# A change to a kernel

A Trainium2 kernel in raw Bass. Each change is traced through the code before it is run; then its result is given, and at the end why.

## The inputs

From the reference program:

~~~python
kernel_name = 'mk_gnn_resnorm_d1_gnn_r8_1375a5'
_drawn_inputs = setup_inputs
def setup_inputs(seed: int=0):
    np.random.seed(seed)
    _w = jnp.asarray
    def _rec_inputs():
        import jax
        import jax.numpy as jnp
        _gk = jax.random.key(seed)
        x = -0.000202 + 1 * jax.random.normal(jax.random.fold_in(_gk, 1), (6250, 128), jnp.float32)
        _s = jax.random.randint(jax.random.fold_in(_gk, 2), (50000,), 0, 6250, jnp.int32)
        _d = jax.random.randint(jax.random.fold_in(_gk, 3), (50000,), 0, 6250, jnp.int32)
        _loop = jnp.arange(6250, dtype=jnp.int32)
        src = jnp.concatenate([_s, _d, _loop])
        dst = jnp.concatenate([_d, _s, _loop])
        _o = jnp.argsort(dst, stable=True)
        src = src[_o]
        dst = dst[_o]
        edge_type_40 = jax.random.randint(jax.random.fold_in(_gk, 13), (106250,), 0, 40, jnp.int32)
        return (x, src, dst, edge_type_40)
    x, src, dst, edge_type_40 = _rec_inputs()
    def _L0_gnn_setup():
        import jax, jax.numpy as jnp
        import numpy as np
        N, E, D, R = (6250, 200000, 128, 40)
        DIFFUSION_STEPS = 1
        key = jax.random.key(seed)
        ks = jax.random.split(key, 8)
        return {'h': jax.random.normal(ks[0], (N, D), dtype=jnp.float32), 'rFeatures': jax.random.normal(ks[1], (R, D), dtype=jnp.float32), 'relation_weights': jax.random.normal(ks[2], (R, D, D), dtype=jnp.float32) * (1.0 / np.sqrt(D)), 'loop_weight': jax.random.normal(ks[3], (D, D), dtype=jnp.float32) * (1.0 / np.sqrt(D)), 'norm': jax.random.uniform(ks[4], (N, 1), dtype=jnp.float32), 'edge_src': jax.random.randint(ks[5], (E,), 0, N, dtype=jnp.int32), 'edge_dst': jax.random.randint(ks[6], (E,), 0, N, dtype=jnp.int32), 'edge_type': jax.random.randint(ks[7], (E,), 0, R, dtype=jnp.int32)}
    _L0_gnn_all = _L0_gnn_setup()
    _L0_gnn_in = {k: v for k, v in _L0_gnn_all.items() if k in ('rFeatures', 'relation_weights', 'loop_weight')}
    del _L0_gnn_all
    return {'x': x, 'src': src, 'dst': dst, 'edge_type_40': edge_type_40, 'L0_gnn_rFeatures': _L0_gnn_in['rFeatures'], 'L0_gnn_relation_weights': _L0_gnn_in['relation_weights'], 'L0_gnn_loop_weight': _L0_gnn_in['loop_weight']}
def setup_inputs(seed=0):
    import zlib
    import numpy as np
    out = dict(_drawn_inputs(seed))
    spreads = {}
    factors = {}
    for name, (base, spread) in spreads.items():
        noise = np.random.default_rng([zlib.crc32(name.encode()), seed]).standard_normal(out[name].shape)
        drawn = base * np.exp(spread * noise) if base else spread * noise
        out[name] = jnp.asarray(drawn.astype(out[name].dtype))
    for name, factor in factors.items():
        out[name] = (out[name] * factor).astype(out[name].dtype)
    return out
~~~

## The kernel

This version passes the check below. Parts that the changes do not touch are left out, as marked.

~~~python
from contextlib import ExitStack
import concourse.bass as bass
from concourse import mybir
ALU = mybir.AluOpType
AX = mybir.AxisListType
F32 = mybir.dt.float32
BF16 = mybir.dt.bfloat16
FP16 = mybir.dt.float16
I32 = mybir.dt.int32
F32R = mybir.dt.float32r
P = 128
N, E, D, R = 6250, 106250, 128, 40
EPS = 1e-05
BANK = 512
BLOCK = P
BLOCKS = -(-N // BLOCK)
LAST_ROWS = N - (BLOCKS - 1) * BLOCK
TPB = 17
TILES = BLOCKS * TPB
FULL = E // P
REST = E - FULL * P
assert TILES * P >= E
WIN = 12
COLS = R + 1
SEGS = 4
SEG = BLOCK + WIN
# ... lines 27 to 29 left out
POS = 20
POS_LOAD = 4
ROW_LOAD = 16
ROUND_SHIFT = 10
ROUND_MULT = -(-(1 << ROUND_SHIFT) // SEGS)
assert all(b * ROUND_MULT >> ROUND_SHIFT == b // SEGS for b in range(BLOCKS + 1))
HOTS = 8
HALF = 8
HALVES = [range(0, HALF), range(HALF, TPB)]
BANKS = 6
assert AHEAD >= BANKS and HOTS > AHEAD
# ... lines 41 to 53 stand in the diff
CHECKS = 7
CLEARS = range(0, 1), range(1, 2)
USED = -(-E // P)
RAW = 2 * TPB
GROUPS = -(-TPB // 2)
HIGH_AHEAD = 4
LOW_AHEAD = 3
LAST = BLOCKS - 1
# ... lines 62 to 68 stand in the diff
STAGE = 4
STAGES = X_ROWS // STAGE + 1
assert X_ROWS % STAGE == 0
STAGE_AT = {0: (1, 4, 7, 10, 13, 16), 1: (2, 5, 8, 11, 14)}
STAGED_FIRST = 2
G_NODES = 448
G_CHUNKS = BLOCKS * BLOCK // G_NODES
G_RELS = 4
G_GROUPS = R // G_RELS
G_SETUP = 2
G_STEPS = 3 + R + 3 * G_CHUNKS
# ... lines 80 to 95 stand in the diff
LAST_USER = {user: USERS[n - BANKS] for n, user in enumerate(USERS) if n >= BANKS}
def bank_of(t):
    return BANK_OF["tile", t]
def build(nc, x, src_main, src_by_tile, src_rest, dst_main, dst_rest, type_main, type_rest, r_features, relation_w, loop_w, out):
    with ExitStack() as ctx:
        x_parts = nc.dram_tensor("x_parts", [N, PARTS * D], F32, kind="Internal").ap()
        def sb(name, shape, dt):
            return ctx.enter_context(nc.sbuf_tensor(name, shape, dt))
# ... lines 104 to 108 left out
        loop = sb("loop", [P, D], F32)
        ident = sb("ident", [P, P], F32)
        ones = sb("ones", [P, P], F32)
# ... lines 112 to 118 left out
        ring = sb("ring", [P, COLS, SEGS * SEG], F32)
        def pieces(flat):
            at = 0
# ... lines 122 to 131 left out
        head, head_next, head_seg, head_off, head_gap, blk_i, rounds, pos_2d = (
            piece(POS)[0:BLOCKS].bitcast(I32) for _ in range(8))
        after = piece(TILES)
        iota_i = piece(R * WIN).bitcast(I32)
        zeros = sb("zeros", [P, COLS, WIN], F32)
        worst = sb("worst", [P, CHECKS], F32)
# ... lines 138 to 141 left out
        g_agg, g_cnt = piece(BLOCKS * BLOCK), piece(BLOCKS * BLOCK)
# ... lines 143 to 146 left out
        rows = sb("rows", [P, TPB, PARTS, D], F32R)
        x_in = sb("x_in", [P, 2, STAGE, D], F32)
        x_out = sb("x_out", [P, 2, STAGE, PARTS, D], F32R)
        by_row = x_out.rearrange("p h n c d -> p (h n) c d")
        by_row_src = x_in[0:1].rearrange("o h n d -> o (h n) d").bitcast(I32)
# ... lines 152 to 166 stand in the diff
        y_sum = sb("y_sum", [P, 1], F32)
        y_mid = sb("y_mid", [P, D], F32)
        rstd = sb("rstd", [P, 1], F32)
        out_sb = sb("out_sb", [P, D], F32)
# ... lines 171 to 187 stand in the diff
        first_src_loaded = sem("first_src_loaded")
        src_loaded = sem("src_loaded")
        heads_loaded = sem("heads_loaded")
        w_loaded = sem("w_loaded")
        loop_loaded = sem("loop_loaded")
        loop_done = sem("loop_done")
# ... lines 194 to 217 left out
        g_step = sem("g_step")
        g_parts = sem("g_parts")
        gather_issued = sem("gather_issued")
        by_row_src_loaded = [sem(f"by_row_src_loaded{j}") for j in range(len(BY_ROW))]
        by_row_landed = [sem(f"by_row_landed{j}") for j in range(len(BY_ROW))]
# ... lines 223 to 226 left out
        copied = sem("copied")
        added = sem("added")
        merged = sem("merged")
        cleared = sem("cleared")
        sums_done = sem("sums_done")
        agg_ready = sem("agg_ready")
        fin_done = sem("fin_done")
        fin_copied = sem("fin_copied")
        ln = sem("ln")
# ... lines 236 to 239 left out
        def at_least(eng, s, v):
            if not isinstance(v, int) or v > 0:
                eng.wait_ge(s, v)
        def known(i, low):
            return not isinstance(i, int) or i >= low
        def known_less(i, high):
            return not isinstance(i, int) or i < high
        def seg_start(eng, block):
            if isinstance(block, int):
                return block % SEGS * SEG
            return eng.snap((block % SEGS) * SEG, min_val=0, max_val=(SEGS - 1) * SEG)
        def clear_ring(copy, segs):
            for s in segs:
                copy(ring[:, :, s * SEG:s * SEG + WIN], zeros[:])
                ins = copy(ring[:, :, s * SEG + BLOCK:(s + 1) * SEG], zeros[:])
            ins.then_inc(ring_zero, 1)
        def tiles_of(i):
            return min(TPB, USED - i * TPB) if isinstance(i, int) else TPB
# ... lines 258 to 266 left out
        def stage_rows(n):
            if n == STAGES - 1:
                return X_LEFT, 1, x[P * X_ROWS:N, :], x_parts[P * X_ROWS:N, :]
            at = slice(n * STAGE, (n + 1) * STAGE)
# ... lines 271 to 274 left out
        def pair_rows(i, j):
            n = min(2 * j + 2, tiles_of(i)) - 2 * j
            at = slice(2 * j, 2 * j + n)
# ... lines 278 to 282 left out
        def window(eng, regs, i, k):
            if k % POS_LOAD == 0:
                n = min(POS_LOAD, TPB - k)
                at = i * POS + k
                eng.load(regs[k:k + n], pos[0:1, at:at + n] if isinstance(i, int) else pos[0:1, bass.ds(at, n)])
            return eng.snap(regs[k], min_val=0, max_val=SEGS * SEG - WIN)
        def path(eng, in_order, in_general):
            eng.wait_ge(path_known, 1)
# ... lines 291 to 296 left out
        def g_tiles(tile):
            def loop_on(eng):
                tile(0)
                with eng.Fori(1, TILES) as t:
                    tile(t)
            return loop_on
        def column(t):
            return slice(t, t + 1) if isinstance(t, int) else bass.ds(t, 1)
# ... lines 305 to 315 stand in the diff
            sp.dma_start(src[:, 0:TPB], src_main[:, 0:TPB]).then_inc(first_src_loaded, 16)
            for t, main in ((dst, dst_main), (typ, type_main)):
# ... lines 318 to 323 left out
            def stage_load(n):
                p, rows_each, of, _ = stage_rows(n)
                to = x_in[0:p, n % 2, 0:rows_each]
                sp.dma_start(to if rows_each > 1 else to.rearrange("p n d -> p (n d)"), of).then_inc(stage_loaded[n % 2], 16)
            def stage_store(n):
                p, rows_each, _, to = stage_rows(n)
                of = x_out[0:p, n % 2, 0:rows_each].bitcast(F32)
# ... lines 331 to 335 left out
            sp.dma_start(loop[:], loop_w).then_inc(loop_loaded, 16)
            sp.dma_start(x_blk[:], x[0:P, :]).then_inc(x_blk_loaded, 16)
            sp.wait_ge(const_done, 1)
            sp.dma_start(w[0:R, R, :], r_features).then_inc(w_loaded, 16)
# ... lines 340 to 342 left out
            for r in range(FREE_W, R, W_LOAD):
                sp.dma_start(w[:, r:r + W_LOAD, :], w_v[:, r:r + W_LOAD]).then_inc(w_loaded, 16)
            sp.wait_ge(pos_ready, 16)
            for r in range(0, FREE_W, W_LOAD):
                sp.dma_start(w[:, r:r + W_LOAD, :], w_v[:, r:r + W_LOAD]).then_inc(w_loaded, 16)
            sp.wait_ge(src_loaded, 2 * 16)
            def in_order():
# ... lines 350 to 357 left out
                index = [sp.alloc_register(f"sp_row{n}") for n in range(ROW_LOAD)]
# ... lines 359 to 371 left out
            def load_by_row_src(j):
                t = BY_ROW[j]
                of = src_by_tile[t:t + 1, :] if t < FULL else src_rest.rearrange("p o -> o p")
# ... lines 375 to 382 left out
        def _(pool):
# ... lines 384 to 424 left out
            def g_gather():
                pool.indirect_dma_start(g_rows, None, x, bass.IndirectOffsetOnAxis(ap=g_src[:], axis=0)).then_inc(
                    g_gathered, 16)
            def in_general():
                for k in range(TPB):
                    pool.wait_ge(gathered[k], 16)
                pool.wait_ge(g_step, G_SETUP)
# ... lines 432 to 442 left out
        def _(act):
# ... lines 444 to 453 left out
            def stage_high_part(n):
# ... lines 455 to 457 left out
                p, rows_each, _, _ = stage_rows(n)
                nc.scalar.copy(x_out[0:p, n % 2, 0:rows_each, 0], x_in[0:p, n % 2, 0:rows_each]).then_inc(stage_high, 1)
            def high(i, j):
                at, whole = pair_rows(i, j)
                for k in range(at.start, at.stop):
# ... lines 463 to 469 stand in the diff
                    if tiles and k < tiles_of(i):
                        t = i * TPB + k
                        if k % 2 == 0:
                            ahead, j = pair_ahead(i, k, HIGH_AHEAD)
                            if isinstance(ahead, int) and ahead < PLAIN_BLOCKS:
                                high(ahead, j)
# ... lines 476 to 483 stand in the diff
                        act.wait_ge(tile_done, t + 1)
# ... lines 485 to 514 stand in the diff
                            act.dma_start(x_blk[0:nxt.shape[0], :], nxt).then_inc(x_blk_loaded, 16)
                        if k == 12:
                            act.wait_ge(ln, c * LN_STEPS + 7)
                            nc.scalar.sqrt(var_root[:], var_eps[:]).then_inc(rooted, 1)
                        if k == 16:
# ... lines 520 to 525 stand in the diff
                nc.scalar.copy(fin_sb[:], ps).then_inc(fin_copied, 1)
# ... lines 527 to 541 stand in the diff
            def root_of_degree(c):
                act.wait_ge(ln, c * LN_STEPS + 1)
                nc.scalar.sqrt(deg_root[:], deg[:]).then_inc(rooted, 1)
            def next_x(c):
                n = min(P, N - (c + 1) * P)
                act.wait_ge(ln, c * LN_STEPS + 4)
                act.dma_start(x_blk[0:n, :], x[(c + 1) * P:(c + 1) * P + n, :]).then_inc(x_blk_loaded, 16)
            def root_and_store(c):
                n = min(P, N - c * P)
                act.wait_ge(ln, c * LN_STEPS + 7)
                nc.scalar.sqrt(var_root[:], var_eps[:]).then_inc(rooted, 1)
# ... lines 553 to 577 stand in the diff
                    stage_high_part(n)
                for j in range(HIGH_AHEAD):
                    high(0, j)
                run(act, step)
                drain()
            path(act, in_order, in_general)
            act.wait_ge(stored, BLOCKS * 16)
        @block.vector
        def _(dve):
            done = [0]
            def chain(ins):
                done[0] += 1
                ins.then_inc(meta, 1)
                dve.wait_ge(meta, done[0])
            nc.vector.memset(zeros[:], 0.0).then_inc(zeros_done, 1)
            nc.vector.memset(hot_type[:, :, R:], 0.0).then_inc(types_padded, 1)
# ... lines 594 to 602 left out
            for b in range(2):
                c = slice(b * half, (b + 1) * half)
                ins = nc.vector.tensor_tensor(rel_f[:, c], dst_f[:, c], lo_ps[b][:, 0:half], ALU.subtract)
# ... lines 606 to 616 left out
            tiles = slice(0, TPB)
            nc.vector.tensor_scalar(head_seg[:, tiles], head[:, tiles], 7, None, ALU.arith_shift_right)
            nc.vector.tensor_scalar(head_off[:, tiles], head[:, tiles], BLOCK - 1, None, ALU.bitwise_and)
            chain(nc.vector.tensor_tensor(head_gap[:, tiles], head_next[:, tiles], head[:, tiles], ALU.subtract))
            nc.vector.tensor_reduce(worst[0:BLOCKS, 2:3], head_gap[:, tiles], AX.X, ALU.max)
            nc.vector.tensor_copy(worst[0:1, 3:4], head[0:1, 0:1])
            chain(nc.vector.tensor_tensor(rounds[:, tiles], head_seg[:, tiles], blk_i[:, tiles], ALU.subtract))
            nc.vector.tensor_reduce(worst[0:BLOCKS, 4:5], rounds[:, tiles], AX.X, ALU.max)
            nc.vector.tensor_reduce(worst[0:BLOCKS, 5:6], rounds[:, tiles], AX.X, ALU.min)
            chain(nc.vector.tensor_reduce(worst[0:BLOCKS, 6:7], rounds[:, SAFE:TPB], AX.X, ALU.min))
            for n, (op, limit) in enumerate(((ALU.is_lt, 0), (ALU.is_gt, 0), (ALU.is_gt, WIN - 1), (ALU.is_gt, WIN - 1),
                                             (ALU.is_gt, 1), (ALU.is_lt, -1), (ALU.is_lt, 0))):
                ins = nc.vector.tensor_scalar(broken[:, n:n + 1], worst[:, n:n + 1], float(limit), None, op)
            ins.then_inc(broken_done, 1)
            dve.wait_ge(broken_summed, 1)
            chain(nc.vector.reduce_sum(broken_sum[:], broken_ps, AX.X))
            nc.vector.tensor_copy(general[0:1, 0:1], broken_sum[:]).then_inc(path_known, 1)
            nc.vector.scalar_tensor_tensor(out=head_off[:, tiles], in0=head_seg[:, tiles], scalar=float(SEG),
                                           in1=head_off[:, tiles], op0=ALU.mult, op1=ALU.add)
            chain(nc.vector.tensor_scalar(rounds[:, tiles], head_seg[:, tiles], float(ROUND_MULT), None, ALU.mult))
            chain(nc.vector.tensor_scalar(rounds[:, tiles], rounds[:, tiles], ROUND_SHIFT, None, ALU.arith_shift_right))
            nc.vector.scalar_tensor_tensor(out=pos_2d[:, tiles], in0=rounds[:, tiles], scalar=-float(SEGS * SEG),
                                           in1=head_off[:, tiles], op0=ALU.mult, op1=ALU.add).then_inc(pos_done, 1)
            dve.wait_ge(const_done, 2)
            dve.wait_ge(loop_loaded, 16)
            nc.vector.tensor_tensor(loop[:], loop[:], ident[:], ALU.add).then_inc(loop_done, 1)
            regs = [dve.alloc_register(f"dve_pos{k}") for k in range(TPB)]
            def stage_low_part(n):
                dve.wait_ge(stage_high, n + 1)
                p, rows_each, _, _ = stage_rows(n)
# ... lines 647 to 649 left out
            def low(i, j):
                at, whole = pair_rows(i, j)
                dve.wait_ge(high_done, i * GROUPS + j + 1)
                nc.vector.tensor_tensor(rows[:, at, 1], whole, rows[:, at, 0].bitcast(F32), ALU.subtract).then_inc(low_done, 1)
# ... lines 654 to 656 left out
            def one_hot_types(i, h):
                ks, t = HALVES[h], i * TPB + HALVES[h][0]
                n = len(ks)
                ts = slice(t, t + n) if isinstance(t, int) else bass.ds(t, n)
                at = slice(ks[0], ks[0] + n)
                nc.vector.tensor_tensor(
                    hot_node[:, at], iota[:, 0:WIN].unsqueeze(1).to_broadcast([P, n, WIN]),
                    rel_f[:, ts].unsqueeze(2).to_broadcast([P, n, WIN]), ALU.is_equal)
# ... lines 665 to 677 stand in the diff
                if k == 7:
                    dve.wait_ge(ln, c * LN_STEPS + 2)
                    if ps is not fin_sb:
                        dve.wait_ge(fin_done, c + 1)
                    nc.vector.tensor_scalar(h_sb[0:n], ps[0:n, 0:D], norm[0:n], 0.0, ALU.mult, ALU.max).then_inc(ln, 1)
                if k == 8:
                    dve.wait_ge(ln, c * LN_STEPS + 3)
                    dve.wait_ge(x_blk_loaded, (c + 1) * 16)
                    nc.vector.tensor_tensor(y_sb[:], h_sb[:], x_blk[:], ALU.add).then_inc(ln, 1)
                if k == 9:
                    dve.wait_ge(ln, c * LN_STEPS + 4)
                    nc.vector.reduce_sum(y_sum[:], y_sb[:], AX.X).then_inc(ln, 1)
                if k == 10:
                    dve.wait_ge(ln, c * LN_STEPS + 5)
                    nc.vector.tensor_scalar(y_mid[:], y_sb[:], float(D), y_sum[:], ALU.mult, ALU.subtract).then_inc(ln, 1)
                if k == 11:
                    dve.wait_ge(ln, c * LN_STEPS + 6)
                    nc.vector.tensor_tensor_reduce(out=h_sb[:], in0=y_mid[:], in1=y_mid[:], scale=1.0 / D ** 3, scalar=EPS,
                                                   op0=ALU.mult, op1=ALU.add, accum_out=var_eps[:]).then_inc(ln, 1)
                if k == 13:
                    dve.wait_ge(rooted, 2 * c + 2)
                    nc.vector.reciprocal(rstd[:], var_root[:]).then_inc(ln, 1)
                if k == 14:
                    dve.wait_ge(ln, c * LN_STEPS + 8)
                    at_least(dve, stored, c * 16)
                    nc.vector.tensor_scalar(out_sb[:], y_mid[:], rstd[:], 1.0 / D, ALU.mult, ALU.mult).then_inc(ln, 1)
            def merge(i, tiles):
                dve.wait_ge(added, i * TPB + SAFE if tiles else USED)
                if not tiles:
                    dve.wait_ge(copied, USED)
                head, tail = seg_start(dve, i - 1), seg_start(dve, i - 2)
                nc.vector.tensor_tensor(
# ... lines 710 to 724 stand in the diff
                    if tiles and k < tiles_of(i):
                        t = i * TPB + k
                        if k % 2 == 0:
                            ahead, j = pair_ahead(i, k, LOW_AHEAD)
                            if isinstance(ahead, int) and ahead < PLAIN_BLOCKS:
# ... lines 730 to 736 stand in the diff
                        if isinstance(i, int) and k in STAGE_AT.get(i, ()):
                            stage_low_part(stage_of(i, k))
# ... lines 739 to 746 stand in the diff
                        nc.vector.tensor_tensor(a, a, win_ps[bank_of(t)][:, :, 0:1], ALU.add).then_inc(added, 1)
# ... lines 748 to 761 stand in the diff
                    one_hot(t, t % HOTS)
                for n in range(STAGED_FIRST):
# ... lines 764 to 770 left out
            def g_tile(t):
                n = [t * G_STEPS + G_SETUP]
                def then(ins):
                    n[0] = n[0] + 1
                    ins.then_inc(g_step, 1)
                    dve.wait_ge(g_step, n[0])
# ... lines 777 to 789 left out
                for q in range(G_CHUNKS):
                    then(nc.vector.tensor_scalar(g_hot, iota[:, 0:G_NODES], g_from[:, q:q + 1], None, ALU.is_equal))
                    dve.wait_ge(g_parts, t * G_CHUNKS + q + 1)
                    at = slice(q * G_NODES, (q + 1) * G_NODES)
                    then(nc.vector.tensor_tensor(g_agg[:, at], g_agg[:, at], g_agg_ps, ALU.add))
                    then(nc.vector.tensor_tensor(g_cnt[:, at], g_cnt[:, at], g_cnt_ps, ALU.add))
            def in_general():
# ... lines 797 to 800 left out
                nc.vector.memset(g_agg, 0.0).then_inc(g_step, 1)
                nc.vector.memset(g_cnt, 0.0).then_inc(g_step, 1)
                dve.wait_ge(g_step, G_SETUP)
# ... lines 804 to 807 left out
        def _(pe):
# ... lines 809 to 811 left out
            for b in range(2):
                ins = nc.tensor.matmul(lo_ps[b][:, 0:half], ones[0:1, :], dst_f[0:1, b * half:(b + 1) * half],
                                       start=True, stop=True)
            ins.then_inc(lo_spread, 1)
            pe.wait_ge(broken_done, 1)
            nc.tensor.matmul(broken_ps, ones[:, 0:1], broken[:], start=True, stop=True).then_inc(broken_summed, 1)
            pe.wait_ge(types_padded, 1)
            def tile(i, k):
# ... lines 820 to 831 left out
                if not known_less(i, PLAIN_BLOCKS) or not isinstance(i, int):
                    if t in BY_ROW:
                        pe.wait_ge(by_row_landed[BY_ROW.index(t)], rows_in_tile(t) * 16)
                    else:
                        pe.wait_ge(gathered[k], gathers_into(k, t) * 16)
                elif k % 2 == 0:
                    pe.wait_ge(low_done, i * GROUPS + k // 2 + 1)
                of = by_row[:, BY_ROW.index(t) % BY_ROW_BUFS] if t in BY_ROW else rows[:, k]
                for part in range(PARTS):
                    ins = nc.tensor.matmul(banks[bank_of(t)][:, 0:R * WIN], of[:, part], hot[:, t % HOTS],
# ... lines 842 to 920 stand in the diff
                nc.tensor.transpose(g_turn_ps, g_rows, ident[:]).then_inc(g_turned, 1)
                pe.wait_ge(g_copied, t + 1)
                for j in range(G_GROUPS):
                    at_least(pe, g_step, t * G_STEPS + G_SETUP + 3 + j * G_RELS)
# ... lines 925 to 927 left out
                for q in range(G_CHUNKS):
# ... lines 929 to 952 stand in the diff
    import concourse.bacc as bacc
# ... lines 954 to 970 left out
~~~

## The check

Each version is built for the chip and then run in the instruction-level simulator with its race detector on. The run must end, and the outputs must be finite and agree with the reference within bounds. A version can fail by a data race, a semaphore race, a deadlock, NaN or inf, wrong values, a read of memory that it has not written, or a refusal by the build. The simulator fills memory that was never written with NaN and refuses most reads of bytes that still belong to an earlier tile. The race detector takes semaphore waits and drains, with what follows from them, as order. Queue order serves between TensorE's matmuls and transposes, except in the row-tile case below; on another engine it does not order a compute instruction's write after an earlier compute instruction's read, whatever the distance. It also counts as data races, when nothing orders them, two engines on one PSUM bank and 32-partition quadrant, reads included; two matmuls from different row tiles of one tiling mode into one bank and quadrant; and two Pool instructions in which different Q7 cores both read or both write the same 16 partitions, the cores being counted from each operand's start partition. A wait on an engine's compute instruction covers its earlier compute instructions. Most reads of SBUF or PSUM bytes last written under another tensor's name are refused, padding included.

## Change 1, to the kernel above

~~~diff
--- before.py
+++ after.py
@@ -41,13 +41,11 @@
 PAIR = 2
 assert HALF % PAIR == 0
 SAFE = 6
-SUMS_FROM = 13
-SUMS_LATE = 12
-LAST_LATE = 8
-LAST_SUMS_FROM = 11
-LAST_SHARE = 3
-FIN_TILE, FIN_LAST_TILE = 3, 11
+LAST_SUMS_FROM = 8
+LAST_SHARE = 4
+FIN_TILE, FIN_LAST_TILES = 3, (10, 13)
 FIN_AT, DEG_AT = 8, 16
+PAIRED = 44
 LN_STEPS = 9
 W_LOAD = 5
 W_LOADS = R // W_LOAD + 1
@@ -62,7 +60,7 @@
 FREE_W = 25
 PLAIN_BLOCKS = 5
 PLAIN = PLAIN_BLOCKS * TPB
-BY_ROW = [i * TPB + TPB // 2 for i in range(7, BLOCKS - 1, 5)] + [-(-E // P) - 1]
+BY_ROW = [i * TPB + TPB // 2 for i in (9, 14, 19, 24, 29, 34, 39, 43, 47)] + [-(-E // P) - 1]
 BY_ROW_BUFS = 8
 X_ROWS = N // P
 X_LEFT = N - P * X_ROWS
@@ -80,16 +78,31 @@
 assert G_CHUNKS * G_NODES == BLOCKS * BLOCK and G_GROUPS * G_RELS == R
 PARTS = 2
 assert STAGED_FIRST + sum(len(v) for v in STAGE_AT.values()) == STAGES and PLAIN_BLOCKS >= 4
-assert USED > LAST * TPB + SUMS_FROM and R % W_LOAD == 0 and FREE_W % W_LOAD == 0
+assert USED > LAST * TPB + LAST_SUMS_FROM and R % W_LOAD == 0 and FREE_W % W_LOAD == 0
+def sum_jobs():
+    jobs = []
+    for c in range(0, PAIRED, 2):
+        jobs.append(((c, c + 1), (c + 2) * TPB + SAFE + 1, (c + 3) * TPB + 12))
+    jobs.append(((PAIRED,), (PAIRED + 1) * TPB + 13, (PAIRED + 2) * TPB + 9))
+    jobs.append(((PAIRED + 1,), (PAIRED + 2) * TPB + 10, (PAIRED + 3) * TPB + 7))
+    jobs.append(((PAIRED + 2,), (PAIRED + 3) * TPB + 8, (PAIRED + 4) * TPB + 5))
+    jobs.append(((PAIRED + 3,), LAST * TPB + LAST_SUMS_FROM, None))
+    return jobs
+JOBS = sum_jobs()
+JOB_OF = {c: j for j, (blocks, _, _) in enumerate(JOBS) for c in blocks}
+assert PAIRED + 3 == LAST - 1
+def fin_at(i, k):
+    if k == FIN_TILE and i >= 4:
+        return i - 4
+    if i == LAST and k in FIN_LAST_TILES:
+        return LAST - 3 + FIN_LAST_TILES.index(k)
+    return None
 def bank_users():
     users = []
     for t in range(USED):
-        i, k = divmod(t, TPB)
         users.append(("tile", t))
-        if k == FIN_TILE and i >= 3:
-            users.append(("fin", i - 3))
-        if k == FIN_LAST_TILE and i == LAST:
-            users.append(("fin", LAST - 2))
+        if fin_at(*divmod(t, TPB)) is not None:
+            users.append(("fin", fin_at(*divmod(t, TPB))))
     return users + [("fin", LAST - 1)]
 USERS = bank_users()
 BANK_OF = {user: n % BANKS for n, user in enumerate(USERS)}
@@ -152,15 +165,13 @@
         hot = sb("hot", [P, HOTS, R * WIN], F32R)
         hot_node = sb("hot_node", [P, TPB, WIN], BF16)
         hot_type = sb("hot_type", [P, TPB, P], BF16)
-        cnt_last = sb("cnt_last", [P, LAST_ROWS], F32)
-        agg_sb = sb("agg_sb", [P, BLOCK], F32)
-        cnt_sb = sb("cnt_sb", [P, BLOCK], F32)
+        agg_sb = sb("agg_sb", [P, 2, 2 * BLOCK + 2], F32)
         deg = sb("deg", [P, 1], F32)
         deg_root = sb("deg_root", [P, 1], F32)
         var_eps = sb("var_eps", [P, 1], F32)
         var_root = sb("var_root", [P, 1], F32)
         norm = sb("norm", [P, 1], F32)
-        fin_sb = sb("fin_sb", [P, D + 1], F32)
+        fin_sb = sb("fin_sb", [P, D], F32)
         h_sb = sb("h_sb", [P, D], F32)
         x_blk = sb("x_blk", [P, D], F32)
         y_sb = sb("y_sb", [P, D], F32)
@@ -171,17 +182,27 @@
         banks = [psum(f"win_ps{b}", [P, BANK]) for b in range(BANKS)]
         win_ps = [b[:, 0:COLS * WIN].rearrange("p (r n) -> p r n", n=WIN) for b in banks]
         def fin_ps(c):
-            return banks[BANK_OF["fin", c]][:, 0:D + 1]
+            return banks[BANK_OF["fin", c]][:, 0:D]
         agg_ps = [psum(f"agg_ps{h}", [P, BANK]) for h in range(2)]
-        def sums_of(c):
-            return agg_ps[c % 2 if isinstance(c, int) else 0][:, 0:BLOCK]
-        free_banks = [b for b in range(BANKS) if b != BANK_OF["fin", LAST - 1]]
+        def sums_of(j):
+            return agg_ps[j % 2][:, 0:len(JOBS[j][0]) * BLOCK]
+        def degrees_of(j, h):
+            return agg_ps[j % 2][:, 2 * BLOCK + h:2 * BLOCK + h + 1]
+        def agg_of(c):
+            h = c % 2 if c < PAIRED else 0
+            return agg_sb[:, JOB_OF[c] % 2, h * BLOCK:(h + 1) * BLOCK]
+        def degree_of(c):
+            h = c % 2 if c < PAIRED else 0
+            return agg_sb[:, JOB_OF[c] % 2, 2 * BLOCK + h:2 * BLOCK + h + 1]
+        free_banks = [b for b in range(BANKS) if b not in (BANK_OF["fin", LAST - 1], BANK_OF["fin", LAST - 2])]
         last_agg_ps = banks[free_banks[0]][:, 0:LAST_ROWS]
         last_fin_ps = banks[free_banks[1]][:, 0:D + 1]
         g_prod_ps = banks[5]
         g_turn_ps, g_agg_ps, g_cnt_ps = (
             banks[b][:, 0:n] for b, n in ((2, P), (3, G_NODES), (4, G_NODES)))
-        g_fin_ps = agg_ps[1][:, 0:D + 1]
+        g_fin_ps = agg_ps[1][:, 0:D]
+        g_sums_ps, g_degrees_ps = agg_ps[0][:, 0:BLOCK], agg_ps[0][:, 2 * BLOCK:2 * BLOCK + 1]
+        g_degree = agg_sb[:, 0, 2 * BLOCK:2 * BLOCK + 1]
         broken_ps = banks[2][0:1, 0:CHECKS]
         lo_ps = banks[0:2]
         edges_loaded = sem("edges_loaded")
@@ -305,11 +326,11 @@
         def nodes(c):
             return slice(c * BLOCK, (c + 1) * BLOCK) if isinstance(c, int) else bass.ds(c * BLOCK, BLOCK)
         def g_finish(eng, step):
-            step(3, False, False, False, True)
-            with eng.Fori(4, BLOCKS + 1) as i:
-                step(i, False, False, False, True)
-            for i in range(BLOCKS + 1, BLOCKS + 3):
-                step(i, False, False, False, True)
+            step(4, False, False, True)
+            with eng.Fori(5, BLOCKS + 2) as i:
+                step(i, False, False, True)
+            for i in range(BLOCKS + 2, BLOCKS + 4):
+                step(i, False, False, True)
         block = ctx.enter_context(nc.Block())
         @block.sync
         def _(sp):
@@ -463,7 +484,7 @@
                     act.wait_ge(gathered[k], (i + 1) * 16)
                 nc.scalar.copy(rows[:, at, 0], whole).then_inc(high_done, 1)
             regs = [act.alloc_register(f"act_pos{k}") for k in range(TPB)]
-            def step(i, tiles, sums, late, fin):
+            def step(i, tiles, sums, fin):
                 if tiles and isinstance(i, int):
                     act.wait_ge(pos_ready, 16)
                 for k in range(TPB):
@@ -476,8 +497,8 @@
                         if k == 0:
                             if isinstance(i, int) and i == 0:
                                 act.wait_ge(ring_zero, len(CLEARS))
-                            if known(i, 1):
-                                act.wait_ge(cleared, i)
+                            if known(i, 2):
+                                act.wait_ge(cleared, i - 1)
                         if isinstance(i, int) and k in STAGE_AT.get(i, ()):
                             stage_high_part(stage_of(i, k))
                         start = window(act, regs, i, k)
@@ -485,30 +506,18 @@
                         at_least(act, copied, t)
                         nc.scalar.copy(ring[:, :, bass.ds(start + 1, WIN - 1)],
                                        win_ps[bank_of(t)][:, :, 1:WIN]).then_inc(copied, 1)
-                    if fin and tiles and k == FIN_TILE:
-                        copy_fin(i - 3, fin_ps(i - 3))
-                    if fin and tiles and not known_less(i, LAST) and k == FIN_LAST_TILE:
-                        copy_fin(LAST - 2, fin_ps(LAST - 2))
-                    if late and k == 8:
-                        c = i - 2
-                        if known(i, 3):
-                            act.wait_ge(merged, i - 2)
-                        at_least(act, fin_done, c)
-                        if not tiles or not known(i, 3):
-                            act.wait_ge(copied, min(i * TPB, USED))
-                            act.wait_ge(added, min(i * TPB, USED))
-                        s = seg_start(act, c)
-                        nc.scalar.copy(cnt_sb[:], ring[:, R, bass.ds(s, BLOCK)] if not isinstance(s, int) else
-                                       ring[:, R, s:s + BLOCK]).then_inc(agg_ready, 1)
-                    if late and k == (SUMS_LATE - 1 if known_less(i, LAST) else LAST_LATE):
-                        act.wait_ge(sums_done, i - 1)
-                        nc.scalar.copy(agg_sb[:], sums_of(i - 2)).then_inc(agg_ready, 1)
+                    if tiles and fin_at(i, k) is not None:
+                        copy_fin(fin_at(i, k), fin_ps(fin_at(i, k)))
+                    if tiles:
+                        for j, (_, _, end) in enumerate(JOBS):
+                            if end == i * TPB + k:
+                                copy_sums(j)
                     if fin:
-                        c = i - 3
+                        c = i - 4
                         if k == 5:
                             act.wait_ge(ln, c * LN_STEPS + 1)
                             nc.scalar.sqrt(deg_root[:], deg[:]).then_inc(rooted, 1)
-                        if k == 10 and known_less(i, BLOCKS + 2):
+                        if k == 10 and known_less(i, BLOCKS + 3):
                             act.wait_ge(ln, c * LN_STEPS + 4)
                             nxt = x[(c + 1) * P:min((c + 2) * P, N), :] if isinstance(c, int) else x[
                                 bass.ds((c + 1) * P, P), :]
@@ -520,6 +529,17 @@
                             act.wait_ge(ln, (c + 1) * LN_STEPS)
                             to = out[c * P:min((c + 1) * P, N), :] if isinstance(c, int) else out[bass.ds(c * P, P), :]
                             act.dma_start(to, out_sb[0:to.shape[0], :]).then_inc(stored, 16)
+            def copy_sums(j):
+                blocks, _, _ = JOBS[j]
+                act.wait_ge(sums_done, j + 1)
+                if j >= 2:
+                    act.wait_ge(fin_done, JOBS[j - 2][0][-1] + 1)
+                    act.wait_ge(ln, JOBS[j - 2][0][-1] * LN_STEPS + 1)
+                if len(blocks) == 2:
+                    nc.scalar.copy(agg_sb[:, j % 2], agg_ps[j % 2][:, 0:2 * BLOCK + 2]).then_inc(agg_ready, 1)
+                else:
+                    nc.scalar.copy(agg_sb[:, j % 2, 2 * BLOCK:2 * BLOCK + 1], degrees_of(j, 0))
+                    nc.scalar.copy(agg_sb[:, j % 2, 0:BLOCK], sums_of(j)).then_inc(agg_ready, 1)
             def copy_fin(c, ps):
                 act.wait_ge(fin_done, c + 1)
                 at_least(act, ln, (c - 1) * LN_STEPS + 3)
@@ -527,15 +547,15 @@
             def g_turn(t):
                 act.wait_ge(g_turned, t + 1)
                 nc.scalar.copy(g_rows_t, g_turn_ps).then_inc(g_copied, 1)
-            def g_finish_step(i, tiles, sums, late, fin):
-                c = i - 3
-                act.wait_ge(g_step, G_SETUP + TILES * G_STEPS)
+            def g_finish_step(i, tiles, sums, fin):
+                c = i - 4
+                act.wait_ge(sums_done, c + 1)
                 at_least(act, fin_done, c)
-                nc.scalar.copy(cnt_sb[:], g_cnt[:, nodes(c)]).then_inc(agg_ready, 1)
-                act.wait_ge(sums_done, c + 1)
-                nc.scalar.copy(agg_sb[:], sums_of(c)).then_inc(agg_ready, 1)
+                at_least(act, ln, (c - 1) * LN_STEPS + 1)
+                nc.scalar.copy(g_degree, g_degrees_ps)
+                nc.scalar.copy(agg_sb[:, 0, 0:BLOCK], g_sums_ps).then_inc(agg_ready, 1)
                 copy_fin(c, g_fin_ps)
-                step(i, tiles, sums, late, fin)
+                step(i, tiles, sums, fin)
             def in_general():
                 g_tiles(g_turn)(act)
                 g_finish(act, g_finish_step)
@@ -553,25 +573,21 @@
                 act.wait_ge(ln, (c + 1) * LN_STEPS)
                 act.dma_start(out[c * P:c * P + n, :], out_sb[0:n, :]).then_inc(stored, 16)
             def drain():
-                s = seg_start(act, LAST - 1)
-                act.wait_ge(merged, LAST - 1)
-                act.wait_ge(fin_done, LAST - 1)
-                nc.scalar.copy(cnt_sb[:], ring[:, R, s:s + BLOCK]).then_inc(agg_ready, 1)
+                root_of_degree(LAST - 3)
+                next_x(LAST - 3)
+                root_and_store(LAST - 3)
+                copy_fin(LAST - 2, fin_ps(LAST - 2))
                 root_of_degree(LAST - 2)
-                act.wait_ge(merged, LAST)
-                s = seg_start(act, LAST)
-                nc.scalar.copy(cnt_last[:], ring[:, R, s:s + LAST_ROWS]).then_inc(agg_ready, 1)
                 next_x(LAST - 2)
                 root_and_store(LAST - 2)
-                act.wait_ge(sums_done, LAST)
-                nc.scalar.copy(agg_sb[:], sums_of(LAST - 1)).then_inc(agg_ready, 1)
+                copy_sums(JOB_OF[LAST - 1])
                 copy_fin(LAST - 1, fin_ps(LAST - 1))
                 root_of_degree(LAST - 1)
                 next_x(LAST - 1)
                 root_and_store(LAST - 1)
                 root_of_degree(LAST)
-                act.wait_ge(sums_done, LAST + 1)
-                nc.scalar.copy(agg_sb[:, 0:LAST_ROWS], last_agg_ps).then_inc(agg_ready, 1)
+                act.wait_ge(sums_done, len(JOBS) + 1)
+                nc.scalar.copy(agg_sb[:, 0, 0:LAST_ROWS], last_agg_ps).then_inc(agg_ready, 1)
                 root_and_store(LAST)
             def in_order():
                 for n in range(STAGED_FIRST):
@@ -665,13 +681,13 @@
                 nc.vector.tensor_tensor(
                     hot_type[:, at, 0:R], iota[:, 0:R].unsqueeze(1).to_broadcast([P, n, R]),
                     typ_f[:, ts].unsqueeze(2).to_broadcast([P, n, R]), ALU.is_equal).then_inc(types_ready, 1)
-            def finish(c, k, ps=fin_sb, n=P):
+            def finish(c, k, degree, ps=fin_sb, n=P):
                 if k == 4:
                     if ps is fin_sb:
                         dve.wait_ge(fin_copied, c + 1)
                     else:
                         dve.wait_ge(last_counted, 1)
-                    nc.vector.tensor_scalar(deg[0:n], ps[0:n, D:D + 1], 1.0, None, ALU.max).then_inc(ln, 1)
+                    nc.vector.tensor_scalar(deg[0:n], degree[0:n], 1.0, None, ALU.max).then_inc(ln, 1)
                 if k == 6:
                     dve.wait_ge(rooted, 2 * c + 1)
                     nc.vector.reciprocal(norm[:], deg_root[:]).then_inc(ln, 1)
@@ -710,15 +726,14 @@
                     ring[:, :, bass.ds(head, WIN)], ring[:, :, bass.ds(head, WIN)],
                     ring[:, :, bass.ds(tail + BLOCK, WIN)], ALU.add).then_inc(merged, 1)
             def clear(i):
-                if known(i, 2):
+                if known(i, 3):
                     dve.wait_ge(merged, i - 1)
-                    dve.wait_ge(sums_done, i - 1)
-                    dve.wait_ge(agg_ready, 2 * (i - 2) + 1)
-                old = seg_start(dve, i - 2)
+                    dve.wait_ge(sums_done, JOB_OF[i - 3] + 1)
+                old = seg_start(dve, i - 3 if known(i, 3) else i + 2)
                 nc.vector.tensor_copy(ring[:, :, bass.ds(old, WIN)], zeros[:])
                 nc.vector.tensor_copy(ring[:, :, bass.ds(old + BLOCK, WIN)], zeros[:]).then_inc(cleared, 1)
-            def step(i, tiles, sums, late, fin):
-                c = i - 3
+            def step(i, tiles, sums, fin):
+                c = i - 4
                 for k in range(TPB):
                     if sums and known(i, 2) and k == SAFE:
                         merge(i, tiles)
@@ -730,7 +745,7 @@
                                 low(ahead, j)
                         if k == 4:
                             one_hot_types(i, 1)
-                        if k == 14 and known_less(i, LAST):
+                        if k == 14 and known_less(i, LAST) and i != 2:
                             clear(i)
                         if k == 13 and known_less(i, LAST):
                             one_hot_types(i + 1, 0)
@@ -739,8 +754,8 @@
                         start = window(dve, regs, i, k)
                         dve.wait_ge(copied, t + 1)
                         at_least(dve, added, t)
-                        if k == 0 and known(i, 1):
-                            dve.wait_ge(cleared, i)
+                        if k == 0 and known(i, 2):
+                            dve.wait_ge(cleared, i - 1)
                         a = ring[:, :, bass.ds(start, 1)]
                         last = min(t + BEHIND, USED - 1)
                         dve.wait_ge(gather_issued, last + 1 - len([n for n in BY_ROW if n <= last]))
@@ -748,14 +763,14 @@
                         if known_less(t + AHEAD, USED):
                             one_hot(t + AHEAD, (t + AHEAD) % HOTS)
                     if fin:
-                        finish(c, k)
+                        finish(c, k, degree_of(c) if tiles else g_degree)
             def drain():
                 merge(LAST + 1, False)
-                for c in range(LAST - 2, LAST):
+                for c in range(LAST - 3, LAST):
                     for k in range(TPB):
-                        finish(c, k)
+                        finish(c, k, degree_of(c))
                 for k in range(TPB):
-                    finish(LAST, k, last_fin_ps, LAST_ROWS)
+                    finish(LAST, k, last_fin_ps[:, D:D + 1], last_fin_ps, LAST_ROWS)
             def in_order():
                 one_hot_types(0, 0)
                 for t in range(AHEAD):
@@ -842,79 +857,62 @@
                                            start=False, stop=(part == PARTS - 1), skip_group_check=True)
                 if k % 2 == 1 or k == tiles_of(i) - 1:
                     ins.then_inc(tile_done, 2 if k % 2 == 1 else 1)
-            slots = TPB - SUMS_FROM + SUMS_LATE
-            late_from = COLS * (TPB - SUMS_FROM) // slots
-            def relations(rs, c):
-                seg = seg_start(pe, c)
+            def relations(rs, j):
+                blocks, _, _ = JOBS[j]
+                seg, n = seg_start(pe, blocks[0]), len(blocks)
+                to = sums_of(j).rearrange("p (b n) -> p b n", b=n)
                 for r in rs:
-                    ins = nc.tensor.matmul(sums_of(c), w[:, r, :], ring[:, r, bass.ds(seg, BLOCK)], start=(r == 0),
-                                           stop=(r == COLS - 1))
+                    of = ring[:, r, seg:seg + n * SEG].rearrange("p (b n) -> p b n", b=n)[:, :, 0:BLOCK]
+                    ins = nc.tensor.matmul(to, w[:, r, :], of, start=(r == 0), stop=(r == COLS - 1))
                 if COLS - 1 in rs:
+                    for h, c in enumerate(blocks):
+                        seg = seg_start(pe, c)
+                        ins = nc.tensor.matmul(degrees_of(j, h), ring[:, R, seg:seg + BLOCK], ones[:, 0:1], start=True,
+                                               stop=True)
                     ins.then_inc(sums_done, 1)
-            def slot(n):
-                return range(COLS * n // slots, COLS * (n + 1) // slots)
-            def late_slot(n):
-                left = COLS - late_from
-                return range(late_from + left * n // LAST_LATE, late_from + left * (n + 1) // LAST_LATE)
+            def sums_from(j):
+                pe.wait_ge(merged, JOBS[j][0][-1])
+                if j == 0:
+                    pe.wait_ge(w_loaded, W_LOADS * 16)
+                at_least(pe, agg_ready, j - 1)
             def finish_sums(c, ps):
-                pe.wait_ge(agg_ready, 2 * (c + 1))
-                if ps is g_fin_ps:
-                    at_least(pe, fin_copied, c)
-                else:
-                    kind, n = LAST_USER["fin", c]
-                    assert kind == "tile"
-                    pe.wait_ge(added, n + 1)
+                pe.wait_ge(agg_ready, JOB_OF[c] + 1)
+                kind, n = LAST_USER["fin", c]
+                pe.wait_ge(added if kind == "tile" else fin_copied, n + 1)
                 if isinstance(c, int) and c == 0:
                     pe.wait_ge(loop_done, 1)
-                nc.tensor.matmul(ps[:, D:D + 1], cnt_sb[:], ones[:, 0:1], start=True, stop=True)
-                nc.tensor.matmul(ps[:, 0:D], agg_sb[:], loop[:], start=True, stop=True).then_inc(fin_done, 1)
-            def step(i, tiles, sums, late, fin):
+                nc.tensor.matmul(ps, agg_of(c), loop[:], start=True, stop=True).then_inc(fin_done, 1)
+            def step(i, tiles, sums, fin):
                 for k in range(TPB):
                     if tiles and k < tiles_of(i):
                         tile(i, k)
-                    if fin and k == FIN_TILE:
-                        finish_sums(i - 3, fin_ps(i - 3) if tiles else g_fin_ps)
-                    if known_less(i, LAST):
-                        if late and k < SUMS_LATE:
-                            relations(slot(TPB - SUMS_FROM + k), i - 2)
-                        if sums and k == SUMS_FROM:
-                            sums_from(i)
-                        if sums and k >= SUMS_FROM:
-                            relations(slot(k - SUMS_FROM), i - 1)
-                    elif tiles:
-                        if k < LAST_LATE:
-                            relations(late_slot(k), i - 2)
-                        if k == FIN_LAST_TILE:
-                            finish_sums(i - 2, fin_ps(i - 2))
-                        if k == LAST_SUMS_FROM:
-                            sums_from(i)
-                        if LAST_SUMS_FROM <= k < tiles_of(i):
-                            at = (k - LAST_SUMS_FROM) * LAST_SHARE
-                            relations(range(at, at + LAST_SHARE), i - 1)
-            def sums_from(i):
-                if known(i, 2):
-                    pe.wait_ge(merged, i - 1)
-                else:
-                    pe.wait_ge(added, i * TPB + SAFE)
-                    pe.wait_ge(w_loaded, W_LOADS * 16)
-                at_least(pe, agg_ready, 2 * (i - 2))
+                    if fin_at(i, k) is not None and k < tiles_of(i):
+                        finish_sums(fin_at(i, k), fin_ps(fin_at(i, k)))
+                    for j, (_, begin, end) in enumerate(JOBS):
+                        if begin == i * TPB + k:
+                            sums_from(j)
+                        if end is None and begin <= i * TPB + k < USED:
+                            at = (i * TPB + k - begin) * LAST_SHARE
+                            relations(range(at, at + LAST_SHARE), j)
+                        elif end is not None and begin <= i * TPB + k < end:
+                            n = i * TPB + k - begin
+                            relations(range(COLS * n // (end - begin), COLS * (n + 1) // (end - begin)), j)
             def drain():
                 done = (tiles_of(LAST) - LAST_SUMS_FROM) * LAST_SHARE
-                relations(range(done, COLS), LAST - 1)
+                relations(range(done, COLS), JOB_OF[LAST - 1])
                 seg = seg_start(pe, LAST)
                 pe.wait_ge(merged, LAST)
                 for r in range(COLS):
                     if r == FIN_AT:
-                        pe.wait_ge(agg_ready, 2 * LAST + 1)
                         finish_sums(LAST - 1, fin_ps(LAST - 1))
                     if r == DEG_AT:
-                        nc.tensor.matmul(last_fin_ps[0:LAST_ROWS, D:D + 1], cnt_last[:], ones[:, 0:1], start=True,
+                        nc.tensor.matmul(last_fin_ps[0:LAST_ROWS, D:D + 1], ring[:, R, seg:seg + LAST_ROWS], ones[:, 0:1], start=True,
                                          stop=True).then_inc(last_counted, 1)
                     ins = nc.tensor.matmul(last_agg_ps, w[:, r, :], ring[:, r, seg:seg + LAST_ROWS], start=(r == 0),
                                            stop=(r == COLS - 1))
                 ins.then_inc(sums_done, 1)
-                pe.wait_ge(agg_ready, 2 * LAST + 2)
-                nc.tensor.matmul(last_fin_ps[0:LAST_ROWS, 0:D], agg_sb[:, 0:LAST_ROWS], loop[:], start=True,
+                pe.wait_ge(agg_ready, len(JOBS) + 1)
+                nc.tensor.matmul(last_fin_ps[0:LAST_ROWS, 0:D], agg_sb[:, 0, 0:LAST_ROWS], loop[:], start=True,
                                  stop=True).then_inc(fin_done, 1)
             def g_tile(t):
                 pe.wait_ge(g_gathered, (t + 1) * 16)
@@ -929,24 +927,28 @@
                     pe.wait_ge(g_step, t * G_STEPS + G_SETUP + 3 + R + 3 * q + 1)
                     nc.tensor.matmul(g_agg_ps, g_msg, g_hot, start=True, stop=True)
                     nc.tensor.matmul(g_cnt_ps, g_type, g_hot, start=True, stop=True).then_inc(g_parts, 1)
-            def g_finish_step(i, tiles, sums, late, fin):
-                c = i - 3
-                pe.wait_ge(g_step, G_SETUP + TILES * G_STEPS)
-                at_least(pe, agg_ready, 2 * c)
-                nc.tensor.matmul(sums_of(c), w[:, R, :], g_cnt[:, nodes(c)], start=True, stop=False)
-                nc.tensor.matmul(sums_of(c), ident[:], g_agg[:, nodes(c)], start=False, stop=True).then_inc(sums_done, 1)
-                step(i, tiles, sums, late, fin)
+            def g_sums(c):
+                at_least(pe, agg_ready, c)
+                nc.tensor.matmul(g_sums_ps, w[:, R, :], g_cnt[:, nodes(c)], start=True, stop=False)
+                nc.tensor.matmul(g_sums_ps, ident[:], g_agg[:, nodes(c)], start=False, stop=True)
+                nc.tensor.matmul(g_degrees_ps, g_cnt[:, nodes(c)], ones[:, 0:1], start=True, stop=True).then_inc(sums_done, 1)
+                pe.wait_ge(agg_ready, c + 1)
+                at_least(pe, fin_copied, c)
+                nc.tensor.matmul(g_fin_ps, agg_sb[:, 0, 0:BLOCK], loop[:], start=True, stop=True).then_inc(fin_done, 1)
             def in_general():
                 pe.wait_ge(w_loaded, W_LOADS * 16)
                 g_tiles(g_tile)(pe)
-                g_finish(pe, g_finish_step)
+                pe.wait_ge(loop_done, 1)
+                pe.wait_ge(g_step, G_SETUP + TILES * G_STEPS)
+                for c in range(BLOCKS):
+                    g_sums(c)
             def in_order():
                 run(pe, step)
                 drain()
             path(pe, in_order, in_general)
 def run(eng, step):
     for i in range(BLOCKS):
-        step(i, True, i >= 1, i >= 2, i >= 3)
+        step(i, True, i >= 1, i >= 4)
 _OUT = (N, D)
 def kernel(x, src, dst, edge_type_40, L0_gnn_rFeatures, L0_gnn_relation_weights, L0_gnn_loop_weight):
     import numpy as np
~~~

### Trace

1. The hunks, in order.
   - Constants: `FIN_LAST_TILES = (10, 13)`, `PAIRED = 44`, `LAST_SUMS_FROM = 8`, `LAST_SHARE = 4`, and a new `BY_ROW` list.
   - `sum_jobs`, `JOBS`, `JOB_OF`, `fin_at` and `bank_users` are new or rewritten. Fins move from i-3 to i-4, and the six-bank rotation changes.
   - SBUF: `agg_sb` becomes [P, 2, 258], `cnt_sb` and `cnt_last` go, and `fin_sb` loses a column.
   - PSUM: sums and degrees share `agg_ps[j % 2]`, and `free_banks` leaves out two banks.
   - `g_finish` runs one step later.
   - ACT: `cleared` waits, fin copies, `copy_sums`, `g_finish_step`, `drain`.
   - DVE: `finish` takes `degree`; `clear` and `drain` change.
   - PE: `relations`, `sums_from`, `finish_sums`, `step`, `drain`, `g_sums`.
   - `run` passes fin from i >= 4.

2. Numbers. BLOCKS is 49, LAST is 48, USED is 831, and `tiles_of(48)` is 831 - 816 = 15. Jobs 0 to 21 cover pairs (0,1) to (42,43). Jobs 22, 23, 24 and 25 cover 44, 45, 46 and 47, so `len(JOBS)` is 26. Job 0 runs over tiles 41 to 62, and job 24 over 807 + 0 = 47*17+8 up to 48*17+5 = 821. Job 25 starts at 824: seven tiles of 4 relations give 28, and `drain` does 28 to 40. All 41 relations are covered. The asserts hold.

3. Is the paired operand legal? Job j starts at seg (2j % 4)*140, either 0 or 280, and takes 280 columns of 560. The view [:, 2, 0:128] has 256 moving columns into 256 fp32 of one bank, within the limit of 512. Degrees go to columns 256 and 257 with start=True. By the Trainium skill's PSUM page, that clears bits of the bank and leaves its data, and the sums group has already ended. No later accumulation joins it before the next start. This closes. SBUF grows by 2064 - 424 - 512 - 512 - 4 = 612 bytes, which is small.

4. Does PE read the ring before it is complete? `sums_from(j)` has `pe.wait_ge(merged, JOBS[j][0][-1])`. For job 0 that is merged >= 1, which `merge(2)` gives at k = 6. That merge waits for added >= 40, and `added` follows `copied` tile by tile. For job 10, merged >= 21 comes from `merge(22)`, before begin 22*17+7. Job 25 waits for 47, from `merge(48)`. This closes.

5. Is a segment cleared too early, or never? `clear(0)` takes seg 2, `clear(1)` seg 3, i = 2 is skipped, and `clear(3)` takes seg 0 for block 4. Block 2 waits cleared >= 1, block 3 >= 2, and block 4 >= 3, which `clear(3)` gives. `clear(3)` waits sums_done >= 1. Job 0 ends with tile 62, while the clear comes at tile 65, so it can be met. `clear(47)` waits sums_done >= 23, and job 22 ends at 46*17+8. This closes.

6. Is `agg_sb` or `agg_ps` reused under a reader? `copy_sums(j)` waits fin_done and `ln` of the last block of job j-2. For job 2 these are fin_done >= 2 and ln >= 10. Block 1 finishes its degree read at i = 5, k = 4, and the copy comes at i = 7, k = 12. For job 24 it waits ln >= 397, which DVE gives at i = 48, k = 4; ACT stands at k = 5. PE waits agg_ready >= j - 1 before it writes a bank again. All of this is met.

7. Banks at the end. The last users are fin 45, tiles 827, 828, 829 (k = 11, 12, 13), fin 46, tile 830, fin 47. Fin 47 shares fin 45's bank, and `finish_sums` chooses `fin_copied` >= 46 for it. `free_banks` leaves out the banks of fins 46 and 47, and merged >= 48 covers the tile readers of the others. This closes.

8. Fin copies in the last block on ACT. The line is `if tiles and fin_at(i, k) is not None: copy_fin(fin_at(i, k), fin_ps(fin_at(i, k)))`. For i = 48, `fin_at` gives 44 at k = 3, 45 at k = 10 and 46 at k = 13. `copy_fin` has `at_least(act, ln, (c - 1) * LN_STEPS + 3)`.
   - c = 44 needs ln >= 43*9+3 = 390. Block 43 was finished in i = 47, so this is met.
   - c = 45 needs ln >= 44*9+3 = 399. DVE gives it at k = 7 of i = 48, after ACT's root at k = 5. This is met.
   - c = 46 needs ln >= 45*9+3 = 408.

9. Who brings `ln` to 408? DVE's step for i = 48 finishes c = 44 only, reaching at most 405. Block 45 is finished in DVE's `drain`, by `for c in range(LAST - 3, LAST)`. Its k = 6 part waits rooted >= 91. That increment comes from `root_of_degree(LAST - 3)`, the first line of ACT's `drain`. ACT reaches it only after the blocked `copy_fin(46)` at k = 13. ACT therefore waits for its own later instruction.

10. Could DVE get around it? It would need `drain` first. Its tile k = 14 has `dve.wait_ge(copied, t + 1)` with t = 830, so 831, and ACT's copy of tile 830 comes after k = 13. DVE stops there with ln at 404, since `finish(44, 13)` is done and `finish(44, 14)` is not. No other printed engine increments `ln` or `rooted`. PE can issue `finish_sums(46)` at k = 13, which gives fin_done but cannot raise `ln`. The cycle has no way out.

11. Does `drain` confirm the slip? It also has `copy_fin(LAST - 2, fin_ps(LAST - 2))`, block 46 again, after the root for 45. So the same fin is copied twice, once in the loop and once where its `ln` wait could be met. Even without the wait, the count of `fin_copied` would be one too high.

12. The general path. The ACT condition is guarded by `tiles`, so `fin_at` never compares a register there. `g_finish` covers c = 0 with 4, 1 to 46 in the loop, and 47 and 48 after it. `next x` stops at i = 52. `g_sums` waits `fin_copied` >= c before it writes `g_fin_ps`. Nothing is found here. Bodies of `tile` and the by-row loads are left out and are not judged.

13. Weighing. Operands, banks, ring clears and `agg_sb` reuse close on printed waits. The one fault is certain on every schedule of the in-order path: at block 48, k = 13, ACT waits ln >= 408 while its own later `root_of_degree(45)` and tile 830's copy are needed to get there. No race is seen before that point. The forecast is a hang near the end of the run.

Verdict before the run: it deadlocks (chance of passing: 3 in 100).

### Result

The version failed with a data race.

~~~text
RaceCondition: Single-core race (core 0)
WRITE(ring) without proper synchronization with prior op WRITE(ring) which is DVE instruction #251, but this WRITE is only synchronized with DVE instructions through #239.
Prior Instruction I-23845 : DVE TensorCopy wait:S[sums_done]>=1 out=[dt.float32@ring_set:[[22960, 128], [560, 41], [1, 12]]] in=[dt.float32@zeros_set:[[492, 128], [1, 492]]] 
Current Instruction I-13424 : ACT TensorCopy out=[dt.float32@ring_set:R[Activation_tmp_13429][[22960, 128], [560, 41], [1, 11]]] in=[dt.float32@win_ps1_set+1:[[512, 128], [12, 41], [1, 11]]]  update:S[copied]++1
~~~

## Trying a fix

The ACT copy lacks order after DVE #251, the first copy of `clear(3)` (`sums_done` >= 1). Its bank is `win_ps1`, so it is tile 67, block 3, k = 16. The check on `rounds` lets a tile of block i start in segment i+1, here segment 0. The old wait `cleared` >= i covered that; the change's `cleared, i - 1` under `known(i, 2)` covers only segment i. `clear(i)` cannot run before k = 14, since an odd block's job ends at k = 12. A repair needs `cleared` >= i from k = 14, for ACT and DVE, and the path check must send earlier spills to the general path. Block 1 lacked its wait too. Behind this lies the hang of steps 8 to 11: `copy_fin(46)` also stands in ACT's loop.

~~~diff
--- before.py
+++ after.py
@@ -42,4 +42,5 @@
 assert HALF % PAIR == 0
 SAFE = 6
+SPILL = 14
 LAST_SUMS_FROM = 8
 LAST_SHARE = 4
@@ -500,4 +501,6 @@
                             if known(i, 2):
                                 act.wait_ge(cleared, i - 1)
+                        if k == SPILL and known(i, 1) and known_less(i, LAST):
+                            act.wait_ge(cleared, i)
                         if isinstance(i, int) and k in STAGE_AT.get(i, ()):
                             stage_high_part(stage_of(i, k))
@@ -507,5 +510,5 @@
                         nc.scalar.copy(ring[:, :, bass.ds(start + 1, WIN - 1)],
                                        win_ps[bank_of(t)][:, :, 1:WIN]).then_inc(copied, 1)
-                    if tiles and fin_at(i, k) is not None:
+                    if tiles and fin_at(i, k) is not None and k < FIN_LAST_TILES[1]:
                         copy_fin(fin_at(i, k), fin_ps(fin_at(i, k)))
                     if tiles:
@@ -638,9 +641,9 @@
             nc.vector.tensor_copy(worst[0:1, 3:4], head[0:1, 0:1])
             chain(nc.vector.tensor_tensor(rounds[:, tiles], head_seg[:, tiles], blk_i[:, tiles], ALU.subtract))
-            nc.vector.tensor_reduce(worst[0:BLOCKS, 4:5], rounds[:, tiles], AX.X, ALU.max)
+            nc.vector.tensor_reduce(worst[0:BLOCKS, 4:5], rounds[:, 0:SPILL], AX.X, ALU.max)
             nc.vector.tensor_reduce(worst[0:BLOCKS, 5:6], rounds[:, tiles], AX.X, ALU.min)
             chain(nc.vector.tensor_reduce(worst[0:BLOCKS, 6:7], rounds[:, SAFE:TPB], AX.X, ALU.min))
             for n, (op, limit) in enumerate(((ALU.is_lt, 0), (ALU.is_gt, 0), (ALU.is_gt, WIN - 1), (ALU.is_gt, WIN - 1),
-                                             (ALU.is_gt, 1), (ALU.is_lt, -1), (ALU.is_lt, 0))):
+                                             (ALU.is_gt, 0), (ALU.is_lt, -1), (ALU.is_lt, 0))):
                 ins = nc.vector.tensor_scalar(broken[:, n:n + 1], worst[:, n:n + 1], float(limit), None, op)
             ins.then_inc(broken_done, 1)
@@ -746,5 +749,5 @@
                         if k == 4:
                             one_hot_types(i, 1)
-                        if k == 14 and known_less(i, LAST) and i != 2:
+                        if k == SPILL and known_less(i, LAST) and i != 2:
                             clear(i)
                         if k == 13 and known_less(i, LAST):
@@ -757,4 +760,6 @@
                         if k == 0 and known(i, 2):
                             dve.wait_ge(cleared, i - 1)
+                        if k == SPILL and known(i, 1) and known_less(i, LAST):
+                            dve.wait_ge(cleared, i)
                         a = ring[:, :, bass.ds(start, 1)]
                         last = min(t + BEHIND, USED - 1)
~~~

DVE issues `clear(i)` before it waits for tile 14's copy, so ACT's new wait can be met. The count after `clear(i)` is i from block 3 on, and blocks 1 and 2 find enough. Gaps of at most 11 nodes keep tiles 14 to 16 within segment i+1. Block 46 is now copied once, in `drain`. The risks are data that reach the next segment before k = 14, which then take the general path, and faults in left-out lines. Chance of passing: 82 in 100.

The patched version passed the check.

The pass confirms both mends together, not each alone or on a chip. Nothing printed shows which path this input took in that run, and the new `cleared` waits and the guard on `copy_fin` are exercised only on the in-order path. It cures race and hang, giving up in-order runs for inputs whose tiles 0 to 13 reach the next segment. The first try's "cannot run before k = 14" is false: job 0's last matmuls come at k = 11, so k = 12 was open. `win_ps1` alone also fits tile 61, but DVE has waited for that tile's copy, through `copied` at k = 13, before it issues `clear(3)`; tile 67 is left. DVE's new wait adds nothing: `copied` already carries the clear through ACT.

## Why change 1 failed

The rule comes from the message: a write to the ring needs a semaphore order after another engine's write to the same bytes. Before the change, `clear(i)` took segment i - 2 and both engines waited `cleared, i` at the start of the block, so segment i + 1 was ready for any spill. A chip could be harmed, because the Trainium skill's overview page says that the engines synchronise only through semaphores: a clear that lands after ACT's copy would erase sums. This is not run.

The second fault has its own rule: an engine must not wait for a count that needs one of its own later instructions. ACT's copy of fin 46 belongs after the root for block 45, where `drain` already had it.

The trace in hindsight. Step 5 went wrong. It checked that block 4 waits for `clear(3)` and ended "This closes", assuming that block 3's tiles write no segment past their own. The printed check `(ALU.is_gt, 1)` on `rounds` admitted a tile one segment ahead. Comparing the old pair, `seg_start(dve, i - 2)` with `cleared, i`, with the new one would have shown the loss. Step 5 also overlooked DVE's own column add at k = 14, which follows `clear(3)` in the code with no wait that covers the clear. ACT's new wait covers it through `copied`.

Step 13's "No race is seen before that point" falls with it, and so do its claims that the ring clears close on printed waits and that the hang is the one fault.

The hang of steps 8 to 10 holds on the printed lines, but it lies in block 48, so the race in block 3 is met first. No run showed it. The patched version lacks it, through `k < FIN_LAST_TILES[1]`.

To carry over. When the clearing of a ring segment is moved later, list every segment that a tile may write, including the spill that the input checks still allow, and compare it with the `cleared` count each engine has waited for at that tile.
